# A change to a kernel

A Trainium2 kernel in raw Bass. Each change is traced through the code before it is run; then its result is given, and at the end why.

## The inputs

From the reference program:

~~~python
kernel_name = 'mk_gnn_resnorm_d4_gnn_r8_19ff22'
~~~

The reference program's inputs, by name, type and shape:

~~~text
x: float32 [6250, 128]
src: int32 [206250]
dst: int32 [206250]
edge_attr_128: float32 [206250, 128]
L0_gnn_W1: float32 [256, 512]
L0_gnn_b1: float32 [512]
L0_gnn_W2: float32 [512, 128]
L0_gnn_b2: float32 [128]
L1_gnn_WQ: float32 [128, 128]
L1_gnn_bQ: float32 [128]
L1_gnn_WK: float32 [128, 128]
L1_gnn_bK: float32 [128]
L1_gnn_WV: float32 [128, 128]
L1_gnn_bV: float32 [128]
L1_gnn_WO: float32 [128, 128]
L1_gnn_bO: float32 [128]
L1_gnn_W1: float32 [128, 128]
L1_gnn_b1: float32 [128]
L1_gnn_W2: float32 [128, 128]
L1_gnn_b2: float32 [128]
L1_gnn_ln1_g: float32 [128]
L1_gnn_ln1_b: float32 [128]
L1_gnn_ln2_g: float32 [128]
L1_gnn_ln2_b: float32 [128]
L2_gnn_We1: float32 [256, 128]
L2_gnn_be1: float32 [128]
L2_gnn_We2: float32 [128, 128]
L2_gnn_be2: float32 [128]
L2_gnn_Wn1: float32 [256, 128]
L2_gnn_bn1: float32 [128]
L2_gnn_Wn2: float32 [128, 128]
L2_gnn_bn2: float32 [128]
L3_gnn_W: float32 [128, 128]
L3_gnn_b: float32 [128]
~~~

## The kernel

This version passes the check below. Parts that the changes do not touch are left out, as marked.

~~~python
from contextlib import ExitStack
import concourse.bass as bass
from concourse import mybir
P = 128
D = 128
HEADS = 8
HEAD = D // HEADS
HIDDEN = 512
G = 31
SC = G * P
W = P
U = 1
# ... lines 13 to 32 left out
def gnn_program(nc, xT, edge_attr, src_index, src_id, dst_id, dst_rows, consts,
                w1, w2, wqkv, wo, aw1, aw2, we1, we2, wn1, wn2, w3t, vectors, row_bqkv, row_be1, row_be2, out):
    NODES = xT.shape[1]
    NG = src_id.shape[1] // G
# ... lines 37 to 40 left out
    NB = HI - 3
    SELF = NB
    BUCKETS = NB + 1
    TILES = -(-BUCKETS // 4) * 4
# ... lines 45 to 49 left out
    assert SPR <= P and E >= SC and HI <= P and NG >= 4 and NODES < 2 ** 15 and BUCKETS <= 50
    ctx = ExitStack()
    with ctx:
        def sb(name, shape, dt=F32, scope=ctx):
            return scope.enter_context(nc.sbuf_tensor(name, shape, dt))
        def sem(name):
            return ctx.enter_context(nc.semaphore(name))
# ... lines 57 to 61 left out
        ident = cst[:, 0:P]
        centre_m = cst[:, 2 * P:3 * P]
        iota = cst[:, 3 * P + W:4 * P + W]
# ... lines 65 to 75 left out
        before = sb("before", [G, G], BF16)
# ... lines 77 to 106 left out
        ps = ctx.enter_context(nc.psum_tensor("ps", [P, 8, 512], F32))
# ... lines 108 to 127 left out
        def over_chunks(row, n):
            return row.unsqueeze(1).broadcast_to([P, n, row.shape[1]])
        def over_columns(col, n):
            return col.unsqueeze(2).broadcast_to([P, col.shape[1], n])
# ... lines 132 to 146 left out
        rel = sb("rel", [P, NG, G], scope=sort_scope)
# ... lines 148 to 154 left out
        def targets_of_pass(dve, done, by):
            dve.tensor_scalar(flat(inside), flat(rel), float(P), None, ALU.is_lt).then_inc(moved0, by)
            dve.wait_ge(moved0, done + by)
            dve.scalar_tensor_tensor(flat(inside), flat(rel), 0.0, flat(inside), ALU.is_ge, ALU.mult).then_inc(moved0, by)
# ... lines 159 to 161 left out
            dve.tensor_scalar(flat(dr1), flat(rel), 1.0, None, ALU.add).then_inc(moved0, by)
            dve.wait_ge(moved0, done + MOVE * by)
        with ExitStack() as prep_scope:
# ... lines 165 to 173 left out
            with nc.Block("prepare") as block:
                @block.sync
                def _(sp):
# ... lines 177 to 188 left out
                    sp.dma_start(sort_rel, rel[:, :, :]).then_inc(sort_stored, 16)
# ... lines 190 to 195 left out
                def _(dve):
# ... lines 197 to 210 left out
                    dve.tensor_scalar(iota1[:, :], iota, 1.0, None, ALU.add).then_inc(const_set, 1)
                    dve.tensor_copy(ident_b[:, :], ident).then_inc(const_set, 1)
                    dve.wait_ge(const_set, 14)
                    dve.tensor_scalar(lower[:, :], iota, lane[:, :], None, ALU.is_gt).then_inc(const_set, 1)
                    dve.tensor_scalar(before[:, :], iota[0:G, 0:G], lane[0:G, :], None, ALU.is_gt).then_inc(const_set, 1)
# ... lines 216 to 218 left out
                    dve.tensor_tensor(low_sb[0:SPR, 4:8], low_sb[0:SPR, 4:8], low_sb[0:SPR, 0:4],
                                      ALU.subtract).then_inc(dst_minmax, 1)
                    dve.tensor_copy(src_f[:, :], src_e[:, :]).then_inc(split_ids, 1)
                    dve.tensor_copy(flat(rel), dst_e[:, :]).then_inc(split_ids, 1)
                    dve.tensor_scalar(parts_e, src_e[:, :], 7, None, ALU.arith_shift_right).then_inc(split_ids, 1)
                    dve.wait_ge(split_ids, 3)
                    dve.tensor_tensor(same_e, src_f[:, :], flat(rel), ALU.is_equal).then_inc(split_ids, 1)
                    dve.tensor_copy(flat(bucket0), parts_e).then_inc(split_ids, 1)
                    dve.wait_ge(split_ids, 5)
                    dve.scalar_tensor_tensor(flat(lo1), flat(bucket0), float(-P), src_f[:, :], ALU.mult,
                                             ALU.add).then_inc(range_max, 1)
                    dve.wait_ge(range_max, 1)
                    dve.tensor_scalar(src_f[:, :], flat(bucket0), -1.0, float(SELF), ALU.mult,
                                      ALU.add).then_inc(range_max, 1)
                    dve.wait_ge(range_max, 2)
                    dve.tensor_scalar(flat(lo1), flat(lo1), 1.0, None, ALU.add).then_inc(split_ids, 1)
                    dve.tensor_tensor(src_f[:, :], src_f[:, :], same_e, ALU.mult).then_inc(range_max, 1)
                    dve.wait_ge(range_max, 3)
                    dve.tensor_tensor(flat(bucket0), flat(bucket0), src_f[:, :], ALU.add).then_inc(split_ids, 1)
                    dve.wait_ge(low_ready, 1)
                    dve.tensor_tensor(rel[:, :, :], rel[:, :, :],
                                      ps[:, 2, 0:NG].unsqueeze(2).broadcast_to([P, NG, G]),
                                      ALU.subtract).then_inc(range_max, 1)
                    dve.tensor_copy(base0[:, :], ps[0:1, 0, 0:NG]).then_inc(passes_set, 1)
                    dve.tensor_reduce(small[:, 0:1], ps[0:1, 1, 0:NG], AX.X, ALU.max).then_inc(passes_set, 1)
                    dve.wait_ge(passes_set, 2)
                    dve.tensor_scalar(base[:, :], base0[:, :], float(NODES - W), None, ALU.min).then_inc(passes_set, 1)
                    dve.tensor_copy(small_i[:, 0:1], small[:, 0:1]).then_inc(passes_set, 1)
                    dve.wait_ge(passes_set, 4)
                    dve.tensor_scalar(small_i[:, 1:2], small_i[:, 0:1], 7, None,
                                      ALU.arith_shift_right).then_inc(passes_set, 1)
                    dve.wait_ge(passes_set, 5)
                    dve.tensor_scalar(loops[:, 0:1], small_i[:, 1:2], float(PAIRS), float(PAIRS),
                                      ALU.mult, ALU.add).then_inc(passes_set, 1)
                    dve.tensor_scalar(n_passes[:, 0:1], small_i[:, 1:2], 1.0, None, ALU.add).then_inc(passes_set, 1)
                    dve.wait_ge(range_max, 4)
                    dve.wait_ge(split_ids, 7)
                    targets_of_pass(dve, 0, 1)
                    dve.wait_ge(loaded, 16 * prep_dma)
                    dve.tensor_scalar(wqkv_sb[:, 0:D], wqkv_sb[:, 0:D], HEAD ** -0.5, None, ALU.mult).then_inc(wq_scaled, 1)
                    dve.tensor_scalar(bqkv_sb[:, 0:D], bqkv_sb[:, 0:D], HEAD ** -0.5, None, ALU.mult).then_inc(wq_scaled, 1)
                    dve.wait_ge(biases_spread, 1)
                    dve.tensor_copy(bias_qkv[:, :], ps[:, 3, 0:3 * D]).then_inc(wq_scaled, 1)
                    dve.tensor_copy(bias_ab[:, :], ps[:, 4, 0:2 * D]).then_inc(wq_scaled, 1)
                @block.tensor
                def _(pe):
                    pe.wait_ge(const_set, 16)
                    pe.wait_ge(rows_loaded, 64)
                    pe.wait_ge(dst_minmax, 3)
                    for c in range(4):
                        cols = slice(c * SPR, (c + 1) * SPR)
                        nc.tensor.matmul(ps[0:1, 0, cols], low_sb[0:SPR, c:c + 1], ident[0:SPR, 0:SPR],
                                         start=True, stop=True)
                        nc.tensor.matmul(ps[0:1, 1, cols], low_sb[0:SPR, 4 + c:5 + c], ident[0:SPR, 0:SPR],
                                         start=True, stop=True)
                        last = nc.tensor.matmul(ps[:, 2, cols], low_sb[0:SPR, c:c + 1].broadcast_to([SPR, P]),
                                                ident[0:SPR, 0:SPR], start=True, stop=True)
                    last.then_inc(low_ready, 1)
                    pe.wait_ge(loaded, 16 * prep_dma)
                    pe.wait_ge(wq_scaled, 2)
                    nc.tensor.matmul(ps[:, 3, 0:3 * D], ones[0:1, 0:P], bqkv_sb[:, :], start=True, stop=True)
                    nc.tensor.matmul(ps[:, 4, 0:2 * D], ones[0:1, 0:P], be1_sb[:, :],
                                     start=True, stop=True).then_inc(biases_spread, 1)
        edges_in = [sem(f"edges_in{b}") for b in range(2)]
        hot0 = sem("hot0")
        vals_kept = sem("vals_kept")
        summed0 = sem("summed0")
        added0 = sem("added0")
        bucketed = sem("bucketed")
        totals_ps = sem("totals_ps")
        totals_sb = sem("totals_sb")
        prefixed = sem("prefixed")
        picked = sem("picked")
        ranked = sem("ranked")
        paid = sem("paid")
        coded = sem("coded")
        rank_spread = sem("rank_spread")
        listed = sem("listed")
        turned_ps = sem("turned_ps")
        kept = sem("kept")
# ... lines 299 to 304 stand in the diff
        TURNED = ps[0:2 * TILES, 7, P:2 * P]
        GP = G + 1
        assert GP == 32 and 8 * BUCKETS <= 512 and 2 * TILES <= P
        def buckets_dve(dve, hot, ids):
            return dve.tensor_tensor(hot[:, 0:G, :], over_chunks(iota1[:, 0:BUCKETS], G), over_columns(ids, BUCKETS),
                                     ALU.is_equal)
        def totals_pe(hot):
            for c in range(G):
                last = nc.tensor.matmul(TOTALS, band[:, G - 1 - c:2 * G - 1 - c], hot[:, c, :],
                                        start=(c == 0), stop=(c == G - 1))
            return last
        def prefix_pe(hot, totals):
            for q in range(4):
                nc.tensor.matmul(PREFIX[:, q, :], lower[:, :], hot[:, 8 * q:8 * q + 8, :].rearrange("p c b -> p (c b)"),
                                 start=True, stop=False, skip_group_check=True)
                for c in range(max(8 * q, 1), min(8 * q + 8, G)):
                    at = (c - 8 * q) * BUCKETS
                    last = nc.tensor.matmul(PREFIX[:, q, at:at + BUCKETS], before[:, c:c + 1].broadcast_to([G, P]),
                                            totals, start=False, stop=(c == min(8 * q + 8, G) - 1),
                                            skip_group_check=True)
            return last
        def pick_dve(dve, chosen, hot):
            return dve.tensor_tensor(chosen[:, :, :].rearrange("p (q c) b -> p q (c b)", q=4), PREFIX,
                                     hot[:, :, :].rearrange("p (q c) b -> p q (c b)", q=4), ALU.mult)
        def codes_pe(rank_hot, pay):
            for c in range(G):
                last = nc.tensor.matmul(CODES, rank_hot[:, c, :], pay[:, c, :, :].rearrange("p w b -> p (w b)"),
                                        start=(c == 0), stop=(c == G - 1))
            return last
        def ranks_dve(dve, chosen, rank):
            return dve.tensor_reduce(rank, chosen[:, :, :], AX.X, ALU.add)
        def rank_hot_dve(dve, rank_hot, rank):
            return dve.tensor_tensor(rank_hot[:, :, :], over_chunks(iota, G), over_columns(rank, P), ALU.is_equal)
        def pay_with(eng, pay, hot, vals):
            for w in range(2):
                last = eng.tensor_tensor(pay[:, :, w, :], hot[:, 0:G, :], over_columns(vals[w], BUCKETS), ALU.mult)
            return last
        with ExitStack() as scope:
            edges = [sb(f"edges{b}", [P, G, D], scope=scope) for b in range(2)]
            dst_hot = [sb(f"dst_hot{b}", [P, G, P], scope=scope) for b in range(2)]
            bucket_hot = [sb(f"bucket_hot{b}", [P, GP, BUCKETS], BF16, scope=scope) for b in range(2)]
            chosen = sb("chosen", [P, GP, BUCKETS], scope=scope)
            rank_all = sb("rank_all", [P, NG, GP], scope=scope)
            rank_hot = sb("rank_hot", [P, G, P], BF16, scope=scope)
            vals = [sb(f"vals{b}", [P, 2, G], BF16, scope=scope) for b in range(2)]
            pay = sb("pay", [P, G, 2, BUCKETS], BF16, scope=scope)
            totals = sb("totals", [G, BUCKETS], BF16, scope=scope)
            list_b = [sb(f"list_b{b}", [P, 2, TILES], BF16, scope=scope) for b in range(2)]
            list_i = [sb(f"list_i{b}", [2 * TILES, P], I16, scope=scope) for b in range(2)]
            rank_max = sb("rank_max", [P, 2], scope=scope)
            row_max = sb("row_max", [1, 8], scope=scope)
            row_i = sb("row_i", [1, 4], I32, scope=scope)
            def of_group(t, g):
                return t[:, ds(g, 1), :].rearrange("p s g -> p (s g)")
            with nc.Block("edge_sums_and_lists") as block:
                @block.sync
                def _(sp):
                    total = passes0(sp)
                    sp.sem_inc(summed0, 2)
                    with sp.Fori(0, total, PAIRS) as first:
                        def load(j, b, at):
                            sp.wait_ge(summed0, j + 1)
                            sp.sem_inc(sp_waited, 1)
                            sp.dma_start(edges[b][:, :, :], edge_attr[at, :].rearrange("(p c) f -> p c f", c=G)
                                         ).then_inc(edges_in[b], 16)
                        with sp.Fori(0, PAIRS - 2) as i:
                            for b in range(2):
                                load((first + i) * 2 + b, b, ds((i * 2 + b) * SC, SC))
                        for g in range(NG - 4, NG):
                            at = min(g * SC, E - SC)
                            load(first * 2 + g, g % 2, slice(at, at + SC))
                @block.gpsimd
                def _(pool):
                    total = passes0(pool)
                    with pool.Fori(0, total) as i:
                        for b in range(2):
                            pool.wait_ge(vals_kept, i * 2 + b + 1)
                            pool.wait_ge(bucketed, i * 2 + b + 1)
                            pool.wait_ge(coded, i * 2 + b + 1)
                            pool.sem_inc(pool_waited, 1)
                            pay_with(pool, pay, bucket_hot[b], [vals[b][:, w, :] for w in range(2)]).then_inc(paid, 1)
                @block.scalar
                def _(act):
                    total = passes0(act)
                    act.sem_inc(totals_sb, 1)
                    act.sem_inc(turned_sb, 1)
                    act.sem_inc(paid, 1)
                    for b in range(2):
                        act.sem_inc(lists_out[b], 16)
                    def vals_step(j, g, b):
                        act.wait_ge(paid, j)
                        act.activation(vals[b][:, 0, :], of_group(dr1, g), ACT.Copy)
                        act.activation(vals[b][:, 1, :], of_group(lo1, g), ACT.Copy).then_inc(vals_kept, 1)
                    def totals_step(j):
                        act.wait_ge(totals_ps, j + 1)
                        act.wait_ge(prefixed, j + 1)
                        act.activation(totals[:, :], TOTALS, ACT.Copy).then_inc(totals_sb, 1)
                    def list_step(j, b):
                        act.wait_ge(coded, j + 2)
                        act.activation(list_b[b][:, :, 0:BUCKETS], CODES.rearrange("p (w t) -> p w t", w=2), ACT.Copy
                                       ).then_inc(listed, 1)
                    def turned_step(j, pair, g, b):
                        act.wait_ge(listed, j + 1)
                        act.activation(slots[:, ds(g, 1), :, :].rearrange("p s w t -> p (s w) t"), list_b[b][:, :, :],
                                       ACT.Copy)
                        act.wait_ge(turned_ps, j + 1)
                        act.wait_ge(lists_out[b], pair * 16 + 16)
                        act.activation(list_i[b][:, :], TURNED, ACT.Copy).then_inc(turned_sb, 1)
                        act.wait_ge(turned_sb, j + 2)
                        act.dma_start(lists[ds(g, 1), :, :].rearrange("s w (t p) -> (s w t) p", p=P), list_i[b][:, :]
                                      ).then_inc(lists_out[b], 16)
                    with act.Fori(0, total, PAIRS) as first:
                        act.wait_ge(moved, first + 1)
                        act.wait_ge(paid, first * 2 + 1)
                        act.activation(vals[0][:, 0, :], of_group(dr1, 0), ACT.Copy)
                        act.activation(vals[0][:, 1, :], of_group(lo1, 0), ACT.Copy).then_inc(vals_kept, 1)
                        totals_step(first * 2)
                        vals_step(first * 2 + 1, 1, 1)
                        totals_step(first * 2 + 1)
                        list_step(first * 2, 0)
                        with act.Fori(0, PAIRS - 1) as i:
                            for d in range(2):
                                g = i * 2 + 1 + d
                                j = first * 2 + g
                                turned_step(j - 1, first + i, g - 1, d)
                                vals_step(j + 1, g + 1, d)
                                totals_step(j + 1)
                                list_step(j, 1 - d)
                        turned_step(first * 2 + NG - 2, first + PAIRS - 1, NG - 2, 0)
                        list_step(first * 2 + NG - 1, 1)
                        turned_step(first * 2 + NG - 1, first + PAIRS - 1, NG - 1, 1)
                    for b in range(2):
                        act.wait_ge(lists_out[b], total * 16 + 16)
                        act.sem_inc(act_waited, 1)
                @block.vector
                def _(dve):
                    total = passes0(dve)
                    dve.sem_inc(added0, 2)
                    dve.sem_inc(ranked, 1)
                    dve.memset(rank_max[:, :], 0.0).then_inc(moved0, 1)
                    for b in range(2):
# ... lines 446 to 458 stand in the diff
                        pick_dve(dve, chosen, bucket_hot[b]).then_inc(picked, 1)
                        dve.wait_ge(picked, j + 1)
                        ranks_dve(dve, chosen, of_group(rank_all, g)).then_inc(ranked, 1)
                        if ahead:
                            bucket_step(j + 1, g + 1, 1 - b)
                        dve.wait_ge(ranked, j + 2)
                        dve.wait_ge(coded, j + 1)
                        rank_hot_dve(dve, rank_hot, rank_all[:, ds(g, 1), 0:G].rearrange("p s g -> p (s g)")
                                     ).then_inc(rank_spread, 1)
                        if ahead:
                            target_step(j + 1, g + 1, 1 - b)
                    def add_step(j, g, b):
                        at = window_start(mybir.EngineType.DVE, g)
                        dve.wait_ge(summed0, j + 3)
                        dve.wait_ge(added0, j + 2)
                        dve.tensor_tensor(acc[:, ds(at, P)], acc[:, ds(at, P)], ps[:, b, 0:P], ALU.add).then_inc(added0, 1)
                    with dve.Fori(0, total, PAIRS) as first:
                        dve.wait_ge(paid, first * 2 + 1)
                        buckets_dve(dve, bucket_hot[0], of_group(bucket, 0)).then_inc(bucketed, 1)
                        target_step(first * 2, 0, 0)
                        rank_step(first * 2, 0, 0, True)
                        add_step(first * 2, 0, 0)
                        with dve.Fori(0, PAIRS - 1) as i:
                            for d in range(2):
                                g = i * 2 + 1 + d
                                j = first * 2 + g
                                rank_step(j, g, 1 - d, True)
                                add_step(j, g, 1 - d)
                        rank_step(first * 2 + NG - 1, NG - 1, 1, False)
                        add_step(first * 2 + NG - 1, NG - 1, 1)
                        dve.wait_ge(paid, first * 2 + NG + 1)
                        dve.tensor_reduce(rank_max[:, 1:2], flat(rank_all), AX.X,
                                          ALU.max).then_inc(range_max, PAIRS)
                        dve.wait_ge(range_max, first * 2 + PAIRS + 4)
                        dve.tensor_tensor(rank_max[:, 0:1], rank_max[:, 0:1], rank_max[:, 1:2],
                                          ALU.max).then_inc(range_max, PAIRS)
                        dve.tensor_scalar(flat(rel), flat(rel), float(W), None, ALU.subtract).then_inc(passes_set, PAIRS)
                        dve.tensor_scalar(base[:, :], base[:, :], float(W), float(NODES - W), ALU.add,
                                          ALU.min).then_inc(passes_set, PAIRS)
                        dve.wait_ge(passes_set, first * 2 + 2 * PAIRS + 7)
                        targets_of_pass(dve, first * MOVE + MOVE + 5, PAIRS)
                        dve.sem_inc(moved, PAIRS)
                @block.tensor
                def _(pe):
# ... lines 503 to 508 stand in the diff
                        totals_pe(bucket_hot[b]).then_inc(totals_ps, 1)
                    def sum_step(j, pair, b):
                        pe.wait_ge(edges_in[b], pair * 16 + 16)
                        pe.wait_ge(hot0, j + 1)
                        pe.wait_ge(added0, j + 1)
                        for c in range(G):
                            last = nc.tensor.matmul(ps[:, b, 0:P], edges[b][:, c, :], dst_hot[b][:, c, :],
                                                    start=(c == 0), stop=(c == G - 1))
                        last.then_inc(summed0, 1)
                    def prefix_step(j, b):
                        pe.wait_ge(totals_sb, j + 2)
                        pe.wait_ge(ranked, j + 1)
                        prefix_pe(bucket_hot[b], totals[:, :]).then_inc(prefixed, 1)
                    def code_step(j):
                        pe.wait_ge(paid, j + 2)
                        pe.wait_ge(rank_spread, j + 1)
                        pe.wait_ge(turned_sb, j + 1)
                        codes_pe(rank_hot, pay).then_inc(coded, 1)
                    def turn_step(j, b):
                        pe.wait_ge(listed, j + 1)
                        nc.tensor.matmul(TURNED, list_b[b][:, :, :].rearrange("p w t -> p (w t)"), ident_b[:, :],
                                         start=True, stop=True).then_inc(turned_ps, 1)
                    with pe.Fori(0, total, PAIRS) as first:
                        totals_step(first * 2, 0)
                        prefix_step(first * 2, 0)
                        sum_step(first * 2, first, 0)
                        totals_step(first * 2 + 1, 1)
                        prefix_step(first * 2 + 1, 1)
                        code_step(first * 2)
                        with pe.Fori(0, PAIRS - 1) as i:
                            for d in range(2):
                                j = (first + i) * 2 + 1 + d
                                turn_step(j - 1, d)
                                sum_step(j, first + i + d, 1 - d)
                                totals_step(j + 1, d)
                                prefix_step(j + 1, d)
                                code_step(j)
                        last = first * 2 + NG - 1
                        turn_step(last - 1, 0)
                        sum_step(last, first + PAIRS - 1, 1)
                        code_step(last)
                        turn_step(last, 1)
            limits_set = sem("limits_set")
            with nc.Block("rounds") as block:
                @block.tensor
                def _(pe):
                    nc.tensor.matmul(ps[0:1, 0, 0:P], rank_max[:, 0:1], ident, start=True, stop=True).then_inc(limits_set, 1)
                    pe.wait_ge(limits_set, 9)
                    nc.tensor.matmul(ps[:, 1, 0:4], ones[0:1, :], row_max[:, 4:8], start=True, stop=True
                                     ).then_inc(limits_set, 1)
                @block.vector
                def _(dve):
                    dve.wait_ge(limits_set, 1)
                    dve.tensor_reduce(row_max[:, 0:1], ps[0:1, 0, 0:P], AX.X, ALU.max).then_inc(limits_set, 1)
                    dve.wait_ge(limits_set, 2)
                    dve.tensor_copy(row_i[:, 0:1], row_max[:, 0:1]).then_inc(limits_set, 1)
                    dve.wait_ge(limits_set, 3)
                    dve.tensor_scalar(row_i[:, 1:2], row_i[:, 0:1], 7, None, ALU.arith_shift_right).then_inc(limits_set, 1)
                    dve.wait_ge(limits_set, 4)
                    dve.tensor_scalar(row_max[:, 1:2], row_i[:, 1:2], 1.0, None, ALU.add).then_inc(limits_set, 1)
                    dve.wait_ge(limits_set, 5)
                    dve.tensor_tensor(row_max[:, 2:3], row_max[:, 1:2], n_passes[:, 0:1], ALU.mult).then_inc(limits_set, 1)
                    dve.tensor_scalar(row_max[:, 4:5], n_passes[:, 0:1], float(W), None, ALU.mult)
                    dve.tensor_scalar(row_max[:, 5:6], row_max[:, 1:2], float(P), None, ALU.mult)
                    dve.tensor_scalar(row_max[:, 6:7], n_passes[:, 0:1], 1.0, float(W), ALU.subtract, ALU.mult)
                    dve.memset(row_max[:, 7:8], 0.0).then_inc(limits_set, 1)
                    dve.wait_ge(limits_set, 7)
                    dve.tensor_scalar(loops[:, 1:2], row_max[:, 2:3], float(PAIRS), None, ALU.mult)
                    dve.tensor_scalar(row_max[:, 3:4], row_max[:, 2:3], 1.0, float(NG - 1), ALU.is_gt,
                                      ALU.mult).then_inc(limits_set, 1)
                    dve.wait_ge(limits_set, 8)
                    dve.tensor_scalar(loops[:, 2:3], row_max[:, 3:4], 1.0, None, ALU.add).then_inc(limits_set, 1)
                    dve.wait_ge(limits_set, 10)
                    dve.tensor_copy(limits[:, :], ps[:, 1, 0:2])
                    dve.tensor_copy(current[:, :], ps[:, 1, 2:4]).then_inc(limits_set, 1)
                    dve.wait_ge(limits_set, 11)
                    dve.tensor_scalar(base[:, :], base0[:, :], current[0:1, 0:1], float(NODES - W), ALU.add,
                                      ALU.min).then_inc(limits_set, 1)
        sort_scope.close()
        def columns(c):
            return ds(c * T, T)
        def bank(l, b):
            return ps[:, 4 * l + b, :]
        centred_ps = sem("centred_ps")
        squared = sem("squared")
        centred = sem("centred")
        variance_ps = sem("variance_ps")
        std_ready = sem("std_ready")
        inverse_ready = sem("inverse_ready")
        inverse_ps = sem("inverse_ps")
        normed = sem("normed")
        x_kept = sem("x_kept")
        split_step = sem("split_step")
        out_stored = [sem(f"out_stored{l}") for l in range(LANES)]
        def node_tiles(scope, layer):
            tiles = {name: [sb(f"{name}{layer}_{l}", [P, T], scope=scope) for l in range(LANES)]
                     for name in ("tmp", "res", "cen", "sqr", "y", "y2")}
            tiles["std"] = [sb(f"std{layer}_{l}", [P, TJ], scope=scope) for l in range(LANES)]
            tiles["inv"] = [sb(f"inv{layer}_{l}", [P, TJ], scope=scope) for l in range(LANES)]
            return tiles
        def norm_pe(pe, t, nth, ready, count_of):
            for l in range(LANES):
                pe.wait_ge(ready, count_of(l) + 1)
                nc.tensor.matmul(bank(l, 1)[:, 0:T], centre_m, t["res"][l][:, :], start=True, stop=True
                                 ).then_inc(centred_ps, 1)
            for l in range(LANES):
# ... lines 615 to 619 left out
            for l in range(LANES):
                pe.wait_ge(inverse_ready, nth + l + 1)
                for j in range(TJ):
                    last = nc.tensor.matmul(bank(l, 3)[:, j * P:(j + 1) * P],
                                            t["inv"][l][:, j:j + 1].broadcast_to([P, P]), ident, start=True, stop=True)
# ... lines 625 to 663 left out
        def batch_tiles(b):
            return [t for t in range(4 * b, 4 * b + 4) if t < BUCKETS]
        def unit_of(b):
            return min(b // 3, 3)
        def unit_tiles(u):
            return 4 * UNITS[u][0], min(4 * UNITS[u][1], BUCKETS)
        RESORT = 19
        def resort_tiles(raw):
# ... lines 672 to 679 left out
            shared = take(GP * BUCKETS)
            r["chosen"] = shared.rearrange("p (c b) -> p c b", b=BUCKETS)
            r["pay"] = shared[:, 0:G * BUCKETS].bitcast(BF16).rearrange("p (c w b) -> p c w b", w=2, b=BUCKETS)
            r["hot"] = take(GP * BUCKETS // 2).bitcast(BF16).rearrange("p (c b) -> p c b", b=BUCKETS)
            for name in ("rel", "ids", "moved", "below", "inside", "bucket", "dr1"):
# ... lines 685 to 689 left out
            r["totals"] = take(BUCKETS // 2).bitcast(BF16)[0:G, :]
            r["list_i"] = take(P // 2).bitcast(I16)[0:2 * TILES, :]
            return r
        def resort_sp(sp, r, step, came, left, state, first, total):
            sp.wait_ge(state, first * 9 + 9 * PAIRS)
            sp.sem_inc(sp_waited, 1)
            with sp.Fori(0, total) as g:
# ... lines 697 to 699 left out
                sp.dma_start(r["rel"], sort_rel[:, ds(g, 1), :].rearrange("p s c -> p (s c)")).then_inc(came, 16)
# ... lines 701 to 703 left out
        def resort_dve(dve, r, step, came, state, first, total):
# ... lines 705 to 726 left out
            with dve.Fori(0, total) as g:
# ... lines 728 to 732 left out
                dve.tensor_scalar(r["moved"], r["rel"], p, None, ALU.subtract).then_inc(step, 1)
# ... lines 734 to 753 left out
                dve.tensor_copy(r["list_f"][:, :, 0:BUCKETS], CODES.rearrange("p (w t) -> p w t", w=2)).then_inc(step, 1)
                after(RESORT)
                dve.sem_inc(dve_waited, 1)
        def resort_pe(pe, r, step, first, total):
            with pe.Fori(0, total) as g:
# ... lines 759 to 766 left out
                nc.tensor.matmul(TURNED, r["list_f"].rearrange("p w t -> p (w t)"), ident, start=True, stop=True
                                 ).then_inc(step, 1)
                pe.wait_ge(step, s * RESORT + RESORT + 1)
        def resort_act(act, r, step, left, first, total):
            with act.Fori(0, total) as g:
                s = first * 2 + g
                act.wait_ge(step, s * RESORT + 7 + 1)
                act.activation(r["totals"], TOTALS, ACT.Copy).then_inc(step, 1)
# ... lines 775 to 919 left out
        with ExitStack() as scope:
# ... lines 921 to 933 left out
            with nc.Block("layer1_edges") as block:
# ... lines 935 to 953 left out
                def _(dve):
# ... lines 955 to 970 left out
                    def batch(pair, g, n):
# ... lines 972 to 974 left out
                        dve.tensor_tensor(slot_hot[n % 2][:, 0:nt, :], over_chunks(iota1[:, :], nt),
                                          over_columns(slots[:, ds(g, 1), 0, 4 * b:4 * b + nt]
# ... lines 977 to 1076 left out
                def _(pe):
# ... lines 1078 to 1116 left out
                    def group(j, d):
                        pe.wait_ge(group_sb1, j + 1)
                        nc.tensor.matmul(ps[:, 6 + d, 256:256 + P], group_sum[d][:, 0:D], ident, start=True, stop=True
# ... lines 1120 to 1296 left out
        with ExitStack() as scope:
# ... lines 1298 to 1309 left out
            with nc.Block("layer2_edges") as block:
# ... lines 1311 to 1329 left out
                def _(dve):
# ... lines 1331 to 1363 left out
                    def batch(pair, g, n):
# ... lines 1365 to 1367 left out
                        dve.tensor_tensor(slot_hot[n % 2][:, 0:nt, :], over_chunks(iota1[:, :], nt),
                                          over_columns(slots[:, ds(g, 1), 0, 4 * b:4 * b + nt]
# ... lines 1370 to 1433 left out
                def _(pe):
# ... lines 1435 to 1472 left out
                    def group(j, d):
                        pe.wait_ge(group_sb2, j + 1)
                        nc.tensor.matmul(ps[:, 6 + d, 256:256 + P], group_sum[d][:, 0:D], ident, start=True, stop=True)
                        nc.tensor.matmul(ps[0:EXTRA, 6 + d, 384:512], group_sum[d][:, D:D + EXTRA], ident,
# ... lines 1477 to 1509 left out
        with ExitStack() as scope:
# ... lines 1511 to 1519 left out
            with nc.Block("layer2_nodes") as block:
                @block.tensor
                def _(pe):
# ... lines 1523 to 1528 left out
                    with pe.Fori(0, STEPS) as n:
# ... lines 1530 to 1548 left out
                        for l in range(LANES):
                            pe.wait_ge(normed, nth2 + tile(l) + 1)
                            for j in range(TJ):
                                nc.tensor.transpose(bank(l, 2 * j)[:, 0:P], t["y"][l][:, j * P:(j + 1) * P],
                                                    ident).then_inc(y_ps, 1)
# ... lines 1554 to 1642 left out
        with ExitStack() as scope:
            y_window = sb("y_window", [P, max(NG, 40), 3 * D], BF16, scope=scope)
            dst_hot = [sb(f"dst_hot3_{i}", [P, 4, P], BF16, scope=scope) for i in range(2)]
# ... lines 1646 to 1651 left out
            with nc.Block("layer3_edges") as block:
# ... lines 1653 to 1664 left out
                def _(dve):
# ... lines 1666 to 1669 left out
                    def hot(first, quad, i, d):
# ... lines 1671 to 1675 left out
                        dve.tensor_tensor(dst_hot[d][:, 0:nt, :], over_chunks(iota1[:, :], nt), over_columns(number[0], P),
                                          ALU.is_equal)
                        dve.tensor_tensor(src_hot[d][:, 0:nt, :], over_chunks(iota1[:, :], nt), over_columns(number[1], P),
# ... lines 1679 to 1713 left out
                def _(pe):
# ... lines 1715 to 1719 left out
                    def count(first, quad, i, d):
# ... lines 1721 to 1724 left out
                        for j in range(nt):
                            last = nc.tensor.matmul(pairs_ps[d][:, j, :], dst_hot[d][:, j, :], src_hot[d][:, j, :],
# ... lines 1727 to 1769 left out
        with ExitStack() as scope:
            t = node_tiles(scope, 3)
            scales = [sb(f"scales{l}", [P, 2 * TJ], scope=scope) for l in range(LANES)]
            with nc.Block("layer3_nodes") as block:
                @block.tensor
                def _(pe):
                    with pe.Fori(0, STEPS) as n:
                        def tile(l):
                            return n * LANES + l
                        for l in range(LANES):
                            pe.wait_ge(scales3, tile(l) + 1)
                            pe.wait_ge(agg3, tile(l) * AGG + AGG)
                            for j in range(2 * TJ):
                                last = nc.tensor.matmul(bank(l, 0)[:, j * P:(j + 1) * P],
                                                        scales[l][:, j:j + 1].broadcast_to([P, P]), ident,
# ... lines 1785 to 1842 left out
    first = np.arange(scs) * SC
# ... lines 1844 to 1894 left out
~~~

## The check

Each version is built for the chip and then run in the instruction-level simulator with its race detector on. The run must end, and the outputs must be finite and agree with the reference within bounds. A version can fail by a data race, a semaphore race, a deadlock, NaN or inf, wrong values, a read of memory that it has not written, or a refusal by the build. The simulator fills memory that was never written with NaN and refuses most reads of bytes that still belong to an earlier tile.

## Change 1, to the kernel above

~~~diff
--- before.py
+++ after.py
@@ -299,6 +299,8 @@
         turned_sb = sem("turned_sb")
         lists_out = [sem(f"lists_out{b}") for b in range(2)]
         moved = sem("moved")
+        iota_set = sem("iota_set")
+        IOTA_PS = ps[:, 2, P:2 * P]
         TOTALS = ps[0:G, 2, 0:BUCKETS]
         PREFIX = ps[:, 3:7, 0:8 * BUCKETS]
         CODES = ps[:, 7, 0:2 * BUCKETS]
@@ -446,13 +448,14 @@
                         dve.memset(bucket_hot[b][:, :, :], 0.0).then_inc(moved0, 1)
                         dve.memset(list_b[b][:, :, BUCKETS:TILES], 0.0).then_inc(moved0, 1)
                     dve.wait_ge(moved0, MOVE + 5)
+                    dve.wait_ge(iota_set, 1)
                     dve.sem_inc(moved, 1)
                     def bucket_step(j, g, b):
                         dve.wait_ge(paid, j)
                         buckets_dve(dve, bucket_hot[b], of_group(bucket, g)).then_inc(bucketed, 1)
                     def target_step(j, g, b):
                         dve.wait_ge(summed0, j + 1)
-                        dve.tensor_tensor(dst_hot[b][:, :, :], over_chunks(iota, G), over_columns(of_group(rel, g), P),
+                        dve.tensor_tensor(dst_hot[b][:, :, :], over_chunks(IOTA_PS, G), over_columns(of_group(rel, g), P),
                                           ALU.is_equal).then_inc(hot0, 1)
                     def rank_step(j, g, b, ahead):
                         dve.wait_ge(prefixed, j + 2)
@@ -503,6 +506,7 @@
                     total = passes0(pe)
                     pe.sem_inc(prefixed, 1)
                     pe.sem_inc(coded, 1)
+                    nc.tensor.matmul(IOTA_PS, ident, iota, start=True, stop=True).then_inc(iota_set, 1)
                     def totals_step(j, b):
                         pe.wait_ge(bucketed, j + 1)
                         pe.wait_ge(totals_sb, j + 1)
~~~

### Trace

1. The diff by hunk.
 - Hunk 1 adds the semaphore `iota_set` and the view `IOTA_PS = ps[:, 2, P:2 * P]`: bank 2, columns 128 to 255, all 128 partitions. `TOTALS = ps[0:G, 2, 0:BUCKETS]` is in the same bank, on partitions 0 to 30.
 - Hunk 2 adds `dve.wait_ge(iota_set, 1)` before `dve.sem_inc(moved, 1)`, and turns the first operand of `target_step` from the SBUF `iota` into `IOTA_PS`.
 - Hunk 3 adds one matmul on the tensor queue, `ident` by `iota` into `IOTA_PS`, incrementing `iota_set`.

2. Is the new matmul legal and right? Both operands are slices of `cst`: `ident = cst[:, 0:P]` and `iota = cst[:, 3 * P + W:4 * P + W]`, each 128 by 128. The output is 128 fp32 columns, 512 bytes of one bank. The identity transposed times `iota` gives `iota`, small integers. The prepare block already reads both slices, for example in `dve.tensor_scalar(iota1[:, :], iota, 1.0, ...)`, so they are loaded earlier. The operation is sound.

3. Is the first read ordered after that write? The matmul carries `.then_inc(iota_set, 1)` itself, so the increment marks its completion. The vector queue waits for 1 before entering its loop. There is one increment and one wait in the printed code, and the tensor queue waits for nothing new before this matmul. No deadlock or semaphore race follows from `iota_set`.

4. Does a later `start=True` on TOTALS destroy the saved iota? `totals_pe` uses `start=(c == 0)` in bank 2. The Trainium skill's PSUM page says such a first matmul clears the written bits over the bank and its quadrants, and leaves the data of bytes it does not write. Nothing accumulates onto `IOTA_PS` afterwards. BUCKETS is at most 50, so columns 0 to 49 and 128 to 255 are disjoint. The values survive.

5. Is the vector operand legal? `over_chunks(IOTA_PS, G)` is [128, 31, 128] with a zero step over chunks. The other input comes from `rel` in SBUF and the output `dst_hot` is in SBUF. There is only one PSUM tensor input, which the same page permits.

6. Can the vector read meet a tensor write in bank 2? First trip, first = 0. The vector queue issues `buckets_dve(dve, bucket_hot[0], ...).then_inc(bucketed, 1)`, then `target_step(0, 0, 0)`, whose only wait is `summed0 >= 1`; `sp.sem_inc(summed0, 2)` meets that at the start. So it reads bank 2 directly after the bucket instruction: 31 * 128 = 3968 elements per partition.
 The tensor queue issues `totals_step(0, 0)`, which waits `bucketed >= 1` and `totals_sb >= 1`. The latter comes from `act.sem_inc(totals_sb, 1)`. The same `bucketed` increment therefore releases the 31 matmuls into `TOTALS`, bank 2, partitions 0 to 30, while the vector engine reads bank 2 on partitions 0 to 127. No wait on either side separates them.

7. Does a later wait order middle trips? Take j = 1 with g = 1. `rank_step(1, 1, 1, True)` runs `bucket_step(2, 2, 0)`, making `bucketed` 3, then `rank_hot_dve`, then `target_step(2, 2, 0)` after `summed0 >= 3`, which needs only sum 0. The tensor queue passes `sum_step(1, ...)` on `hot0 >= 2`, given by the previous target step, then runs `totals_step(2, 0)` on `bucketed >= 3` and `totals_sb >= 3`. Its writes can fall inside target step 2. The last rank step has `ahead` False, so it has no target read, but a further pass restarts with the step 6 pattern.

8. Is the scalar engine also involved? `act.activation(totals[:, :], TOTALS, ACT.Copy)` reads bank 2 after `totals_ps` and `prefixed`, and neither is tied to the end of target step j. That is a second unordered pair in quadrant 0.

9. Do disjoint columns excuse it? The Trainium skill's PSUM page says two engines in one bank and 32-partition quadrant collide whatever addresses they touch, reads against reads included, and the hardware does not arbitrate. Quadrant 0 is shared here. Before the change `target_step` read only SBUF, so this is new.

10. Weighing: arithmetic, the `iota_set` handshake and operand legality hold. The bank 2 conflict between `target_step` and `totals_pe` is met on the very first trip, both released by one increment, with a vector read thousands of elements long. The forecast is a data race of the PSUM bank kind. The remaining doubt is whether the detector judges by bank or by bytes.

Verdict before the run: it fails with a data race (chance of passing: 14 in 100).

### Result

The version failed with a data race.

~~~text
PsumBankConflict: PSUM bank conflict (core 0): PE WRITE(ps) and the earlier DVE READ(ps) both use PSUM bank 2, partitions 0-31, and nothing orders them: the earlier instruction is DVE instruction #52 and engine PE is only synchronized with DVE instructions through #51.
Prior Instruction I-507 : DVE TensorTensor wait:S[summed0]>=R[DVE_tmp_502] out=[dt.float32@dst_hot0_set:[[3968, 128], [1, 3968]]] in=[dt.float32@ps_set+1152:[[4096, 128], [0, 31], [1, 128]], dt.float32@rel_set:[[1612, 128], [1, 31], [0, 128]]] op=AluOpType.is_equal  update:S[hot0]++1
Current Instruction I-751 :  PE Matmult wait:S[totals_sb]>=R[PE_tmp_747] out=[dt.float32@ps_set+1024:[[4096, 31], [1, 50]]] in=[dt.bfloat16@bucket_hot0_set:[[1600, 128], [1, 50]], dt.bfloat16@band_set+30:[[61, 128], [1, 31]]] start_tensor_calc=True stop_tensor_calc=False tile_size=(128, 32) tile_position=(0, 0) 
~~~

## Trying a fix

Step 6 found this fault. DVE #52, I-507, is the first `target_step`, reading `IOTA_PS` at ps+1152; PE I-751 is the first `TOTALS` matmul at ps+1024, synchronized only through #51, `buckets_dve`. `totals_step` must also wait for target step j, which protects the later ScalarE copy too.

~~~diff
--- before.py
+++ after.py
@@ -511,4 +511,5 @@
                         pe.wait_ge(bucketed, j + 1)
                         pe.wait_ge(totals_sb, j + 1)
+                        pe.wait_ge(hot0, j + 1)
                         totals_pe(bucket_hot[b]).then_inc(totals_ps, 1)
                     def sum_step(j, pair, b):
~~~

Target j now ends before totals j and its ScalarE copy. Target j+1 follows `prefixed >= j + 2`, whose prefix waited for that copy through `totals_sb`, so bank 2 alternates. The new risk is a deadlock, but target j+1 needs only prefix j, codes and sums through j-1, and earlier payments; all precede totals j+1. The remaining doubt is the check's treatment of iota after another `start=True` in its bank. Chance of passing: 88 in 100.

The patched version passed the check.

The run confirms that ordering target j before totals j clears the conflict, and that iota in bank 2 passes the check; the patched version was not run on a chip. The patch cures the fault and gives up the overlap of target j with totals j. At a pass boundary "needs only prefix j, codes and sums through j-1" is false: target j+1 also follows sum j, through `add_step`. That sum still precedes totals j+1.

## Why change 1 failed

The rule that decides is in the Trainium skill's PSUM page: two engines are kept apart by bank and 32-partition quadrant, not by address. A chip would be harmed too, since the page reports errors and wrong data for such an overlap. Before the change `target_step` took `iota` from SBUF, so `totals_step` needed no wait on `hot0`; the later one in `sum_step` was enough.

The trace in hindsight. The forecast of the trace was right, and step 6 decided it.

Step 10's "both released by one increment" is false as worded: of these two, `bucketed` releases only the tensor queue's matmuls, and the target read waits on `summed0` and follows the bucket instruction in queue order, as step 6 says.

Step 10's doubt, whether the detector judges by bank or by bytes, is settled: disjoint columns were refused by bank and partitions. Step 8's second pair, the scalar read of TOTALS against the target read, was not reported; the patched version orders it as well. Step 7's middle-trip overlap fits the waits but was not reported on its own. The contents of `iota` in step 2 rest on left-out lines.

To carry over. When an SBUF operand is moved into a spare part of a PSUM bank, list every other engine's access to that bank and those quadrants, and find the wait that ends each one; disjoint columns do not help. Check the order in both directions, each access against the one before and the one after, including across the pass boundary.
